# A change to a kernel

A Trainium2 kernel in raw Bass. Each change is traced through the code before it is run; then its result is given, and at the end why.

## The inputs

From the reference program:

~~~python
kernel_name = 'mk_lm_tower_d1_tok_ids1024_r4_34e422'
~~~

The reference program's inputs, by name, type and shape:

~~~text
x: int32 [16, 128]
L0_tok_level_emb: float32 [32, 256]
L0_attn_Wq: float32 [256, 256]
L0_attn_bq: float32 [256]
L0_attn_Wk: float32 [256, 64]
L0_attn_bk: float32 [64]
L0_attn_Wv: float32 [256, 64]
L0_attn_bv: float32 [64]
L0_attn_Wo: float32 [256, 256]
L0_attn_bo: float32 [256]
L0_ffn_W1: float32 [1024, 256]
L0_ffn_b1: float32 [1024]
L0_ffn_W2: float32 [256, 1024]
L0_ffn_b2: float32 [256]
~~~

## The kernel

This version passes the check below. Parts that the changes do not touch are left out, as marked.

~~~python
from contextlib import ExitStack
import concourse.bass as bass
from concourse import mybir
F32 = mybir.dt.float32
F32R = mybir.dt.float32r
BF16 = mybir.dt.bfloat16
I32 = mybir.dt.int32
ALU = mybir.AluOpType
ACT = mybir.ActivationFunctionType
AX_X = mybir.AxisListType.X
P = 128
OPEN_TOKENS = (40, 91, 123)
CLOSE_TOKENS = (41, 93, 125)
EMB_SCALE = 0.15
EPS = 1e-5
ABSENT = -1e30
def level_tower(nc, x, emb, Wq, bq, Wk, bk, Wv, bv, Wo, bo, W1, b1, W2, b2, out):
    B, S = x.shape
    L, D = emb.shape
    KVD = Wk.shape[1]
    HD = 16
    KV = KVD // HD
    G = D // HD // KV
    F = W1.shape[0]
    KC = D // P
    FC = F // P
    BG = P // L
    NG = B // BG
    HALF = NG // 2
    H2 = G // 2
    GB = BG * KV
    RH = HALF * P
    VW = KVD + KV
# ... lines 34 to 36 left out
    with ctx:
        def sb(name, shape, dt=F32):
            return ctx.enter_context(nc.sbuf_tensor(name, shape, dt))
        def sem(name):
            return ctx.enter_context(nc.semaphore(name))
        pswt = [ctx.enter_context(nc.psum_tensor(f"pswt{i}", [P, 512], F32)) for i in range(2)]
        psmisc = [ctx.enter_context(nc.psum_tensor(f"psmisc{i}", [P, 512], F32)) for i in range(2)]
        psg = [ctx.enter_context(nc.psum_tensor(f"psg{i}", [P, 512], F32)) for i in range(NG)]
        tok3 = sb("tok3", [3 * B, S], I32)
        emb1 = sb("emb1", [L, D])
        emb4 = sb("emb4", [P, D])
        wq = sb("wq", [P, KC, D])
        wqh = sb("wqh", [P, KC, 2, P])
        wk1 = sb("wk1", [P, KC, KVD])
        wk = sb("wk", [P, KC, 2, KVD])
        bkc = sb("bkc", [P, 1])
        bq2 = sb("bq2", [2, P])
        wv = sb("wv", [P, KC, KVD])
        bvr = sb("bvr", [1, KVD])
        wo = sb("wo", [P, H2, D])
        bo_bc = sb("bo_bc", [P, D])
        b2_bc = sb("b2_bc", [P, D])
        b1c = sb("b1c", [P, FC])
# ... lines 60 to 66 stand in the diff
        seld = sb("seld", [3 * B, B], BF16)
        sele = sb("sele", [B, P], BF16)
        seln = sb("seln", [P, B], BF16)
        two = sb("two", [2, 2 * L])
        above = sb("above", [B, P])
        gone = sb("gone", [P, P], BF16)
        ones16 = sb("ones16", [B, P], BF16)
        bm = sb("bm", [P, BG])
        km = sb("km", [P, KV])
# ... lines 76 to 82 stand in the diff
        jlev = sb("jlev", [P, P], I32)
        jseq = sb("jseq", [B, P], I32)
        opc = sb("opc", [3 * B, 2])
# ... lines 86 to 88 left out
        rep = sb("rep", [P, P], BF16)
        mhalf = sb("mhalf", [P, 1])
        opened = sb("opened", [3 * B, S])
# ... lines 92 to 98 stand in the diff
        cb = sb("cb", [P, NG, BG], BF16)
        cpos = sb("cpos", [P, B])
        st1 = sb("st1", [L, 6])
        mv1 = sb("mv1", [L, 2])
        ve1 = sb("ve1", [L, 1])
        rs1 = sb("rs1", [L, 1])
        xn1 = sb("xn1", [L, D])
        xT1 = sb("xT1", [P, KC, L])
        xT4 = sb("xT4", [P, KC, BG, L])
# ... lines 108 to 111 left out
        vo = sb("vo", [P, VW])
        voc = sb("voc", [P, B, VW])
        eb = sb("eb", [P, D])
        pmx = sb("pmx", [P, 2, P])
        pmT = sb("pmT", [P, 2, P])
        top = sb("top", [P, 2, P])
        mhi = sb("mhi", [P, P], F32R)
        ms = sb("ms", [P, P], F32R)
        et = sb("et", [P, NG, BG, P])
        rec = sb("rec", [P, NG, GB])
        cn = sb("cn", [P, NG, BG * KVD])
        cT = sb("cT", [P, NG, H2, BG, L])
        hq = sb("hq", [P, NG, D])
        hb = sb("hb", [P, NG, D])
        st2 = sb("st2", [P, NG, 6])
        mv2 = sb("mv2", [P, NG, 2])
        ve2 = sb("ve2", [P, NG])
        rs2 = sb("rs2", [P, NG])
        mr2 = sb("mr2", [P, NG])
# ... lines 131 to 142 stand in the diff
        NH = 2 * FC
        hr = sb("hr", [P, NHR, RH])
        hh = sb("hh", [P, NH, RH], F32R)
        hl = sb("hl", [P, NH, RH], F32R)
        fin = sb("fin", [P, NG, D])
        osb = aw[:].rearrange("p w n -> p (w n)").rearrange("p (g b d) -> p g b d", g=NG, b=BG)
        d_tok, d_emb, d_emb4, d_wq, d_wk, d_wv, d_bq, d_bk, d_bv = (sem("d_" + n) for n in "tok emb emb4 wq wk wv bq bk bv".split())
        d_bo, d_b1, d_b2 = (sem("d_" + n) for n in "bo b1 b2".split())
        d_w1 = [sem(f"d_w1_{i}") for i in range(2)]
        d_w2 = [sem(f"d_w2_{i}") for i in range(2)]
# ... lines 153 to 155 left out
        c_iota = sem("c_iota")
        c_misc = sem("c_misc")
        c_pnum = sem("c_pnum")
        c_ident = sem("c_ident")
# ... lines 160 to 166 left out
        c_sel = sem("c_sel")
        c_bm = sem("c_bm")
        c_mod = sem("c_mod")
        c_rep = sem("c_rep")
# ... lines 171 to 173 left out
        c_row = sem("c_row")
# ... lines 175 to 183 left out
        v_code = sem("v_code")
        v_endx = sem("v_endx")
        p_ends = sem("p_ends")
        v_top = sem("v_top")
# ... lines 188 to 191 left out
        v_cpos = sem("v_cpos")
# ... lines 193 to 195 left out
        g_rs1 = sem("g_rs1")
        v_xn1 = sem("v_xn1")
        p_xT1 = sem("p_xT1")
# ... lines 199 to 205 stand in the diff
        v_ktm = sem("v_ktm")
        v_khi = sem("v_khi")
        v_klo = sem("v_klo")
        a_qhi = sem("a_qhi")
# ... lines 210 to 216 stand in the diff
        a_pmT = sem("a_pmT")
        p_max = sem("p_max")
        a_mhi = sem("a_mhi")
        v_ms = sem("v_ms")
# ... lines 221 to 234 left out
        g_mr2 = sem("g_mr2")
        a_xn2 = sem("a_xn2")
        p_xT2 = sem("p_xT2")
# ... lines 238 to 250 stand in the diff
        v_hh = sem("v_hh")
        v_hl = sem("v_hl")
        p_acc = sem("p_acc")
# ... lines 254 to 260 left out
        def rounded_by_dve(n):
            return sum(m in ROUND_ON_VECTOR for m in range(n + 1))
        block = ctx.enter_context(nc.Block())
# ... lines 264 to 271 stand in the diff
        def _(sp):
            sp.dma_start(emb1[:], emb).then_inc(d_emb, 16)
            sp.dma_start(wk1[:], Wk.rearrange("(c p) n -> p c n", p=P)).then_inc(d_wk, 16)
            sp.dma_start(wq[:], Wq.rearrange("(c p) n -> p c n", p=P)).then_inc(d_wq, 16)
            sp.dma_start(bkc[:], bk.unsqueeze(0).unsqueeze(2).to_broadcast([2, KVD, 1])).then_inc(d_bk, 16)
            sp.dma_start(bq2[:], bq.rearrange("(k a e d) -> a e k d", k=KV, a=2, e=2)).then_inc(d_bq, 16)
            sp.dma_start(wv[:], Wv.rearrange("(c p) n -> p c n", p=P)).then_inc(d_wv, 16)
            sp.dma_start(bvr[:], bv.unsqueeze(0)).then_inc(d_bv, 16)
            for i in range(2):
                c = slice(i * FC // 2, (i + 1) * FC // 2)
                sp.dma_start(w1[:, c, :], w1_rows[:, c, :]).then_inc(d_w1[i], 16)
            for i in range(2):
                sp.dma_start(w2[:, i, :], w2_rows[:, i, :]).then_inc(d_w2[i], 16)
# ... lines 285 to 287 left out
            sp.dma_start(emb4[:], emb.unsqueeze(0).to_broadcast([BG, L, D])).then_inc(d_emb4, 16)
            sp.dma_start(bo_bc[:], bo.unsqueeze(0).to_broadcast([P, D])).then_inc(d_bo, 16)
            sp.dma_start(b1c[:], b1.rearrange("(p j) -> p j", j=FC)).then_inc(d_b1, 16)
            sp.dma_start(b2_bc[:], b2.unsqueeze(0).to_broadcast([P, D])).then_inc(d_b2, 16)
# ... lines 292 to 300 left out
            sp.wait_ge(d_out, 16 * 2 * NG)
        @block.gpsimd
        def _(pool):
            nc.gpsimd.iota(pidx[:], pattern=[[0, 1]], base=0, channel_multiplier=1).then_inc(c_iota, 1)
            nc.gpsimd.iota(ridx[:], pattern=[[-1, P]], base=P, channel_multiplier=1).then_inc(c_iota, 1)
            nc.gpsimd.iota(jdx[:], pattern=[[1, GB]], base=0, channel_multiplier=0).then_inc(c_iota, 1)
# ... lines 307 to 309 left out
            nc.gpsimd.memset(clip[:].rearrange("b (s e) -> b s e", e=2)[:, :, 0:1], float(1 - L)).then_inc(c_clip, 1)
            nc.gpsimd.iota(jseq[:], pattern=[[BG, NG], [0, 2], [1, BG], [0, KV]], base=0, channel_multiplier=0).then_inc(c_iota, 1)
            nc.gpsimd.iota(jlev[:], pattern=[[0, KV], [1, L]], base=0, channel_multiplier=0).then_inc(c_iota, 1)
            nc.gpsimd.memset(ones[:], 1.0).then_inc(c_ones, 1)
# ... lines 314 to 316 left out
            for i in range(2):
                nc.gpsimd.memset(reset[:, i].rearrange("p (k l) -> p k l", l=L)[:, :, i:i + 1], ABSENT).then_inc(c_reset, 1)
            pool.wait_ge(v_ve1, 1)
            pool.wait_ge(c_misc, 1)
# ... lines 321 to 338 stand in the diff
                c = slice(h * HALF, (h + 1) * HALF)
                pool.wait_ge(v_ve2, (h + 1) * HALF)
                nc.gpsimd.tensor_tensor(rs2[:, c], ve2[:, c], mhalf[:].to_broadcast([P, HALF]), ALU.pow).then_inc(g_rs2, 1)
                pool.wait_ge(g_rs2, h + 1)
                for g in gs:
                    nc.gpsimd.tensor_scalar(mr2[:, g:g + 1], mv2[:, g, 0:1], rs2[:, g:g + 1], -1.0, ALU.mult, ALU.mult).then_inc(g_mr2, 1)
                for g in gs:
                    nc.gpsimd.tensor_tensor(hb[:, g, :], hq[:, g, :], b2_bc[:], ALU.add).then_inc(g_hb, 1)
        @block.scalar
        def _(act):
            act.dma_start(tok3[:], x.unsqueeze(0).to_broadcast([3, B, S])).then_inc(d_tok, 16)
            act.wait_ge(v_warm, 2)
            nc.scalar.activation(tiny[0:1, 1:2], tiny[0:1, 0:1], ACT.Exp).then_inc(a_table, 1)
            def q_columns(k):
                return (wqh[:, k].rearrange("p a (e k d) -> p (a e) k d", e=2, k=KV),
                        wq[:, k, :].rearrange("p (k h d) -> p h k d", k=KV, h=G))
            act.wait_ge(d_wk, 16)
            nc.scalar.activation(wk[:], wk1[:].unsqueeze(2).to_broadcast([P, KC, 2, KVD]), ACT.Copy).then_inc(a_wk, 1)
            act.wait_ge(d_wq, 16)
            for k in range(KC):
                nc.scalar.activation(*q_columns(k), ACT.Copy).then_inc(a_wqh, 1)
            act.wait_ge(p_xT1, 1)
            nc.scalar.activation(xT1[:].rearrange("p k l -> p (k l)"), psmisc[0][:, 0:KC * L], ACT.Copy).then_inc(a_xT1, 1)
            def query_hi(i):
                act.wait_ge(p_q, 1)
                c = slice(64 * i, 64 * i + 64)
                nc.scalar.activation(qs[c, :].rearrange("p (a e l) -> p a e l", a=2, e=2)[:, :, i, :],
                                     psg[3][c, 0:2 * L].rearrange("p (a l) -> p a l", a=2), ACT.Copy).then_inc(a_qhi, 1)
            def prefix_out():
                act.wait_ge(p_pmT, 1)
                nc.scalar.activation(pmT[:].rearrange("p v n -> p (v n)"), psmisc[0][:, 0:2 * P], ACT.Copy).then_inc(a_pmT, 1)
# ... lines 370 to 387 stand in the diff
            def ctx_out(g):
                act.wait_ge(p_cT, g + 1)
                nc.scalar.activation(cT[:, g].rearrange("p e b l -> p (e b l)"), psg[g][:, 0:D], ACT.Copy).then_inc(a_cT, 1)
# ... lines 391 to 393 left out
            def x_hi(g):
                act.wait_ge(p_xT2, g + 1)
                nc.scalar.activation(xhi[:, :, g, :], psg[g][:, 0:KC * P].rearrange("p (k n) -> p k n", k=KC),
                                     ACT.Copy).then_inc(a_xhi, 1)
            def hidden(h, j):
                n = h * FC + j
# ... lines 400 to 404 left out
                nc.scalar.activation(hr[:, n % NHR, :], pswt[n % 2][:, 0:RH], ACT.Relu, bias=b1c[:, j:j + 1]).then_inc(a_hr, 1)
                if n not in ROUND_ON_VECTOR:
                    nc.scalar.activation(hh[:, n, :], pswt[n % 2][:, 0:RH], ACT.Relu, bias=b1c[:, j:j + 1]).then_inc(a_hh, 1)
            def result(g):
                for b in range(2):
                    act.wait_ge(p_out, g * BG + b + 1)
                    ins = nc.scalar.activation(osb[:, g, b, :], out_banks(g)[b][:, 0:D], ACT.Copy)
# ... lines 412 to 443 stand in the diff
            hidden(0, 5)
            norm_rows(2)
# ... lines 446 to 455 stand in the diff
            hidden(1, 3)
            result(0)
            hidden(1, 4)
# ... lines 459 to 465 left out
        def _(dve):
# ... lines 467 to 469 left out
            V.memset(opc[:, 0:1], float(OPEN_TOKENS[2])).then_inc(c_opc, 1)
            V.memset(opc[:, 1:2], float(CLOSE_TOKENS[2])).then_inc(c_opc, 1)
# ... lines 472 to 474 left out
            V.memset(opc[0:2 * B, 0:1], float(OPEN_TOKENS[1])).then_inc(c_opc, 1)
            V.memset(opc[0:2 * B, 1:2], float(CLOSE_TOKENS[1])).then_inc(c_opc, 1)
            dve.wait_ge(c_iota, 1)
            V.tensor_scalar(pint[:, 0:1], pidx[:], L - 1, None, ALU.bitwise_and).then_inc(c_mod, 1)
            V.tensor_scalar(pint[:, 1:2], pidx[:], 4, KV - 1, ALU.logical_shift_right, ALU.bitwise_and).then_inc(c_mod, 1)
            V.tensor_scalar(pint[:, 2:3], pidx[:], 5, None, ALU.logical_shift_right).then_inc(c_mod, 1)
            V.tensor_scalar(pint[:, 3:4], pidx[:], GB - 1, None, ALU.bitwise_and).then_inc(c_mod, 1)
            dve.wait_ge(c_opc, 4)
            V.memset(opc[0:B, 0:1], float(OPEN_TOKENS[0])).then_inc(c_opc, 1)
            V.memset(opc[0:B, 1:2], float(CLOSE_TOKENS[0])).then_inc(c_opc, 1)
            dve.wait_ge(c_mod, 4)
            V.tensor_copy(pnum[:], pint[:]).then_inc(c_pnum, 1)
            dve.wait_ge(c_iota, 2)
            V.tensor_scalar(identf[:], ridx[:], float(P), None, ALU.is_equal).then_inc(c_ident, 1)
            dve.wait_ge(c_pnum, 1)
            dve.wait_ge(c_iota, 3)
            V.tensor_scalar(seld[:], jdx[0:3 * B, :], pnum[0:3 * B, 3:4], None, ALU.is_equal).then_inc(c_seld, 1)
            V.tensor_scalar(two[:].rearrange("p (a l) -> p a l", a=2), jdx[0:2, 0:2].unsqueeze(2).to_broadcast([2, 2, L]),
                            pnum[0:2, 0:1], None, ALU.is_equal).then_inc(c_two, 1)
# ... lines 494 to 500 stand in the diff
            dve.wait_ge(d_tok, 16)
            dve.wait_ge(c_opc, 6)
            V.tensor_scalar(opened[:], tok3[:], opc[:, 0:1], None, ALU.is_equal).then_inc(v_cmp, 1)
# ... lines 504 to 507 left out
            V.scalar_tensor_tensor(drop[:].rearrange("b (s e) -> b s e", e=2)[:, :, 0], tok3[:], opc[:, 1:2], opened[:],
                                   ALU.is_equal, ALU.subtract).then_inc(v_drop, 1)
            dve.wait_ge(v_mv1, 1)
            V.tensor_scalar(ve1[:], mv1[:, 1:2], EPS / EMB_SCALE ** 2, None, ALU.add).then_inc(v_ve1, 1)
            V.tensor_scalar(selb[:].rearrange("p (n l) -> p n l", l=L), jdx[0:B, :].unsqueeze(2).to_broadcast([B, GB, L]),
                            pnum[0:B, 0:1], None, ALU.is_equal).then_inc(c_selb, 1)
            dve.wait_ge(c_iota, 4)
            V.tensor_scalar(sele[:], jseq[:], pnum[0:B, 0:1], None, ALU.is_equal).then_inc(c_sele, 1)
            def norm_table():
                dve.wait_ge(g_rs1, 1)
                V.tensor_scalar(xn1[:], emb1[:], mv1[:, 0:1], rs1[:, 0:1], ALU.subtract, ALU.mult).then_inc(v_xn1, 1)
            levels = lev[:].rearrange("b (s e) -> b s e", e=2)[:, :, 1]
            def level_scan():
                dve.wait_ge(p_drop, 1)
                dve.wait_ge(c_clip, 2)
                V.tensor_tensor_scan(lev[:], pswt[1][0:B, 0:2 * S], clip[:], 0.0, ALU.subtract, ALU.max).then_inc(v_lev, 1)
            def level_ends():
                dve.wait_ge(v_lev, 1)
                V.tensor_reduce(ends[:, 0:1], levels, AX_X, ALU.max).then_inc(v_ends, 1)
# ... lines 527 to 540 stand in the diff
                V.tensor_scalar(above[:], jlev[0:B, :], ends[:, 0:1], None, ALU.is_gt).then_inc(v_above, 1)
                dve.wait_ge(v_above, 1)
                dve.wait_ge(v_zero, 2)
                V.scalar_tensor_tensor(gone[0:B, :], jlev[0:B, :], ends[:, 1:2], above[:], ALU.is_lt, ALU.add).then_inc(v_gone, 1)
            def key_blocks():
# ... lines 546 to 548 left out
                V.scalar_tensor_tensor(ktm[:].rearrange("p (k l) -> p k l", k=KV),
                                       psmisc[1][:, 0:L].unsqueeze(1).to_broadcast([P, KV, L]), bkc[:, 0:1],
                                       km[:].unsqueeze(2).to_broadcast([P, KV, L]), ALU.add, ALU.mult).then_inc(v_ktm, 1)
# ... lines 552 to 554 left out
            def key_lo():
                dve.wait_ge(v_khi, 1)
                V.tensor_tensor(klo[:], ktm[:], khi[:].bitcast(F32), ALU.subtract).then_inc(v_klo, 1)
            def query_lo(i):
                c = slice(64 * i, 64 * i + 64)
                o = slice(64 - 64 * i, P - 64 * i)
                dve.wait_ge(a_qhi, i + 1)
                V.tensor_tensor(qs[o, :].rearrange("p (a e l) -> p a e l", a=2, e=2)[:, :, i, :],
                                psg[3][c, 0:2 * L].rearrange("p (a l) -> p a l", a=2),
                                qs[c, :].bitcast(F32).rearrange("p (a e l) -> p a e l", a=2, e=2)[:, :, i, :],
                                ALU.subtract).then_inc(v_qlo, 1)
            def level_onehot(i):
                dve.wait_ge(p_lev, 1)
                V.tensor_scalar(oh[:, 2 * i:2 * i + 2, :].rearrange("p g s -> p (g s)"), pswt[0][:, 256 * i:256 * (i + 1)], pnum[:, 0:1],
                                None, ALU.is_equal).then_inc(v_oh, 1)
            def level_counts(i):
                dve.wait_ge(v_oh, i + 1)
                V.tensor_reduce(cnt[:, 2 * i:2 * i + 2], oh[:, 2 * i:2 * i + 2, :].bitcast(F32), AX_X, ALU.add).then_inc(v_cnt, 1)
            def count_blocks():
# ... lines 574 to 592 stand in the diff
                V.tensor_tensor(vo[:, 0:KVD].rearrange("p (k d) -> p k d", k=KV),
                                pswt[0][:, 0:KVD].rearrange("p (k d) -> p k d", k=KV),
# ... lines 595 to 620 stand in the diff
                V.reciprocal(rec[:, g, :].rearrange("p (b k) -> p b k", b=BG), src[:, :, KVD:VW]).then_inc(v_rec, 1)
            def normalise(g):
                src = psg[g][:, 0:BG * VW].rearrange("p (b v) -> p b v", b=BG)
                dve.wait_ge(v_rec, g + 1)
                V.tensor_tensor(cn[:, g, :].rearrange("p (b k d) -> p b k d", b=BG, k=KV),
                                src[:, :, 0:KVD].rearrange("p b (k d) -> p b k d", k=KV),
                                rec[:, g, :].rearrange("p (b k) -> p b k", b=BG).unsqueeze(3).to_broadcast([P, BG, KV, HD]),
                                ALU.mult).then_inc(v_cn, 1)
            def table_bias():
                dve.wait_ge(d_bo, 16)
                dve.wait_ge(d_emb4, 16)
                V.scalar_tensor_tensor(eb[:], emb4[:], EMB_SCALE, bo_bc[:], ALU.mult, ALU.add).then_inc(v_eb, 1)
            def add_table(g):
# ... lines 634 to 636 left out
                V.tensor_tensor(hq[:, g, :], psg[g][:, 0:D], eb[:], ALU.add).then_inc(v_hq, 1)
# ... lines 638 to 643 left out
            def variance_eps(g):
                dve.wait_ge(v_mv2, g + 1)
                V.tensor_scalar(ve2[:, g:g + 1], mv2[:, g, 1:2], EPS, None, ALU.add).then_inc(v_ve2, 1)
            def x_lo(g):
                dve.wait_ge(a_xhi, g + 1)
                V.tensor_tensor(xlo[:, :, g, :], psg[g][:, 0:KC * P].rearrange("p (k n) -> p k n", k=KC),
                                xhi[:, :, g, :].bitcast(F32), ALU.subtract).then_inc(v_xlo, 1)
            def hidden_lo(h, j):
                n = h * FC + j
# ... lines 653 to 658 left out
                V.tensor_tensor(hl[:, n, :], hr[:, n % NHR, :], hh[:, n, :].bitcast(F32), ALU.subtract).then_inc(v_hl, 1)
            def final(g):
                dve.wait_ge(p_acc, g + 1)
                dve.wait_ge(g_hb, g + 1)
                V.tensor_tensor(fin[:, g, :], psmisc[g % 2][:, 0:D], hb[:, g, :], ALU.add).then_inc(v_fin, 1)
            def result(g):
                for b in range(2, BG):
                    dve.wait_ge(p_out, g * BG + b + 1)
                    ins = V.tensor_copy(osb[:, g, b, :], out_banks(g)[b][:, 0:D])
# ... lines 668 to 673 stand in the diff
            key_blocks()
            key_hi()
            query_lo(0)
            key_lo()
            query_lo(1)
            gone_levels()
# ... lines 680 to 695 stand in the diff
            inverse_sums(0)
            normalise(0)
            inverse_sums(1)
            normalise(1)
            ternary(0, 2)
# ... lines 701 to 709 left out
            ternary(0, 3)
            inverse_sums(2)
            normalise(2)
            x_lo(0)
# ... lines 714 to 721 stand in the diff
            ternary(1, 2)
            ternary(1, 3)
            add_table(2)
# ... lines 725 to 758 left out
        def _(pe):
            mm = nc.tensor.matmul
# ... lines 761 to 766 left out
            def drops():
                pe.wait_ge(v_drop, 1)
                pe.wait_ge(c_seld, 1)
                mm(pswt[1][0:B, 0:2 * S], seld[:], drop[:], start=True, stop=True).then_inc(p_drop, 1)
            def table_t():
                pe.wait_ge(v_xn1, 1)
                pe.wait_ge(c_ident, 1)
                for k in range(KC):
                    ins = nc.tensor.transpose(psmisc[0][:, k * L:(k + 1) * L], xn1[:, k * P:(k + 1) * P], identf[0:L, 0:L])
                ins.then_inc(p_xT1, 1)
            def levels_out():
# ... lines 778 to 780 left out
                for g in range(NG):
                    ins = mm(pswt[0][:, g * S:(g + 1) * S], selb[:, g * P:(g + 1) * P], levels, start=True, stop=True)
                ins.then_inc(p_lev, 1)
            def keys():
                pe.wait_ge(a_xT1, 1)
                pe.wait_ge(a_wk, 1)
                for k in range(KC):
                    ins = mm(psmisc[1][:, 0:L], wk[:, k].rearrange("p r n -> p (r n)"), xT1[:, k, :], start=(k == 0), stop=(k == KC - 1))
                ins.then_inc(p_k, 1)
            def query_bias():
                pe.wait_ge(c_two, 1)
                pe.wait_ge(d_bq, 16)
                mm(psg[3][:, 0:2 * L], bq2[:], two[:], start=True, stop=False, skip_group_check=True)
            def queries():
                pe.wait_ge(a_xT1, 1)
                pe.wait_ge(a_wqh, KC)
                for a in range(2):
                    for k in range(KC):
                        ins = mm(psg[3][:, a * L:(a + 1) * L], wqh[:, k, a, :], xT1[:, k, :], start=False, stop=(k == KC - 1),
# ... lines 800 to 806 stand in the diff
                pe.wait_ge(v_oh, 2)
                pe.wait_ge(d_bv, 16)
                mm(pswt[0][:, 0:KVD], ones[0:1, :], bvr[:], start=True, stop=False)
                pe.wait_ge(d_wv, 16)
                pe.wait_ge(g_xT4, 1)
                for k in range(KC):
                    mm(pswt[0][:, 0:KVD], xT4[:, k].rearrange("p b l -> p (b l)"), wv[:, k, :], start=False, stop=(k == KC - 1))
            def counts():
                pe.wait_ge(v_cb, 1)
                pe.wait_ge(c_rep, 1)
                mm(pswt[0][:, KVD:KVD + B], rep[:], cb[:].rearrange("p g b -> p (g b)"), start=True, stop=True).then_inc(p_cnt, 1)
            def scores():
                pe.wait_ge(v_klo, 1)
                pe.wait_ge(v_qlo, 2)
                mm(psmisc[1][:, 0:P], qs[:], khi[:], start=True, stop=False)
                mm(psmisc[1][:, 0:P], qs[:], klo[:], start=False, stop=True).then_inc(p_s, 1)
            def prefix_t():
                for i in range(2):
                    pe.wait_ge(v_pmx, i + 1)
                    ins = nc.tensor.transpose(psmisc[0][:, i * P:(i + 1) * P], pmx[:, i, :], identf[:])
# ... lines 827 to 838 stand in the diff
                    pe.wait_ge(c_seln, 1)
                    pe.wait_ge(v_gone, 1)
                mm(psg[g][:, :], gone[:], seln[:, g * BG:(g + 1) * BG].unsqueeze(2).to_broadcast([P, BG, P]), start=False, stop=True)
            def less_max():
                pe.wait_ge(v_ms, 1)
                pe.wait_ge(c_sel, 1)
                for b in range(BG):
                    for g in range(NG):
                        q = slice(L * g, L * (g + 1))
                        ins = mm(psg[g][:, b * P:(b + 1) * P], sel[q, b * P:(b + 1) * P], ms[q, :], start=False, stop=True,
# ... lines 849 to 855 stand in the diff
                ins.then_inc(p_ctx, 1)
            def context_t(g):
                pe.wait_ge(v_cn, g + 1)
                dst = psg[g][:, 0:D].rearrange("p (e b l) -> p b e l", e=H2, b=BG)
                for b in range(BG):
                    for a in range(2):
                        q = slice(64 * a, 64 * a + 64)
                        ins = mm(dst[q, b], cn[q, g, b * KVD:(b + 1) * KVD], identf[q, q], start=True, stop=True)
                ins.then_inc(p_cT, 1)
            def out_proj(g):
# ... lines 866 to 869 left out
                for e in range(H2):
                    ins = mm(psg[g][:, 0:D], cT[:, g, e].rearrange("p b l -> p (b l)"), wo[:, e, :], start=(e == 0), stop=(e == H2 - 1))
                ins.then_inc(p_wo, 1)
            def rows_t(g):
                pe.wait_ge(a_xn2, g + 1)
                for k in range(KC):
# ... lines 876 to 919 stand in the diff
                    pe.wait_ge(a_hr, n - 1)
                    if n - 2 not in ROUND_ON_VECTOR:
                        pe.wait_ge(a_hh, rounded_by_act(n - 2))
                for m, part in enumerate((xhi, xlo)):
                    for k in range(KC):
                        ins = mm(pswt[n % 2][:, 0:RH], w1T[:, j, k, :], part[:, k, HALF * h:HALF * (h + 1), :].rearrange("p g n -> p (g n)"),
                                 start=(m == 0 and k == 0), stop=(m == 1 and k == KC - 1))
                ins.then_inc(p_f1, 1)
            def ffn2(j, g):
                n = g // HALF * FC + j
                r = g % HALF
                pe.wait_ge(v_hl, n + 1)
                if j == 0 and g == 1:
# ... lines 933 to 940 stand in the diff
                if j == FC - 1:
                    ins.then_inc(p_acc, 1)
# ... lines 943 to 949 stand in the diff
                    pe.wait_ge(a_hh, rounded_by_act(NH - 1))
                for b in range(BG):
                    if g == NG - 1 and b == 3:
                        pe.wait_ge(a_out, g)
                    elif 1 <= g < NG - 1 and b % 2 == 0:
                        pe.wait_ge((a_out, v_out)[b // 2], g)
                    q = slice(L * b, L * (b + 1))
                    mm(out_banks(g)[b][:, 0:D], oh[q, g, :].bitcast(F32), fin[q, g, :], start=True, stop=True).then_inc(p_out, 1)
            pe.wait_ge(v_warm, 1)
            warm_up(8, psg[0])
            drops()
            table_t()
            query_bias()
            queries()
# ... lines 964 to 993 stand in the diff
            abs_total(1)
            out_proj(2)
# ... lines 996 to 1007 stand in the diff
            ffn1(0, 5)
            ffn2(1, 1)
            rows_t(2)
# ... lines 1011 to 1072 left out
~~~

## The check

Each version is built for the chip and then run in the instruction-level simulator with its race detector on. The run must end, and the outputs must be finite and agree with the reference within bounds. A version can fail by a data race, a semaphore race, a deadlock, NaN or inf, wrong values, a read of memory that it has not written, or a refusal by the build. The simulator fills memory that was never written with NaN and refuses most reads of bytes that still belong to an earlier tile. The race detector takes semaphore waits and drains, with what follows from them, as order. Queue order serves between TensorE's matmuls and transposes, except in the row-tile case below; on another engine it does not order a compute instruction's write after an earlier compute instruction's read, whatever the distance. It also counts as data races, when nothing orders them, two engines on one PSUM bank and 32-partition quadrant, reads included; two matmuls from different row tiles of one tiling mode into one bank and quadrant; and two Pool instructions in which different Q7 cores both read or both write the same 16 partitions, the cores being counted from each operand's start partition. A wait on an engine's compute instruction covers its earlier compute instructions. Most reads of SBUF or PSUM bytes last written under another tensor's name are refused, padding included.

## Change 1, to the kernel above

~~~diff
--- before.py
+++ after.py
@@ -60,7 +60,6 @@
         w1 = sb("w1", [P, FC, D])
         w2 = sb("w2", [P, KC, F])
         identf = sb("identf", [P, P])
-        ident2 = sb("ident2", [P, P], BF16)
         ones = sb("ones", [P, P])
         sel = sb("sel", [P, 512], F32R)
         selb = sb("selb", [B, 512], BF16)
@@ -76,7 +75,6 @@
         pidx = sb("pidx", [P, 1], I32)
         pint = sb("pint", [P, 4], I32)
         pnum = sb("pnum", [P, 4])
-        pm64 = sb("pm64", [P, 1])
         lowrow = sb("lowrow", [P, 1])
         ridx = sb("ridx", [P, P], I32)
         jdx = sb("jdx", [P, GB], I32)
@@ -92,7 +90,7 @@
         drop = sb("drop", [3 * B, 2 * S], BF16)
         clip = sb("clip", [B, 2 * S])
         lev = sb("lev", [B, 2 * S], BF16)
-        ends = sb("ends", [B, 4])
+        ends = sb("ends", [B, 5])
         endx = sb("endx", [B, 2, P], BF16)
         oh = sb("oh", [P, NG, S], F32R)
         cnt = sb("cnt", [P, NG])
@@ -131,12 +129,11 @@
         xn2 = sb("xn2", [P, NG, D])
         xhi = sb("xhi", [P, KC, NG, P], F32R)
         xlo = sb("xlo", [P, KC, NG, P], F32R)
-        asum = sb("asum", [P, 4])
-        gam = sb("gam", [P, 4])
+        asum = sb("asum", [P, 2, FC // 2])
+        gam = sb("gam", [P, 2])
         thr = sb("thr", [P, 2])
         aw = sb("aw", [P, 2, 2048])
         sg = sb("sg", [P, 2, 2048], BF16)
-        tern = sb("tern", [P, 2, 2048], BF16)
         w1T = sb("w1T", [P, FC, KC, P], F32R)
         w2T = sb("w2T", [P, FC, D], F32R)
         NHR = 4
@@ -199,7 +196,7 @@
         a_xT1 = sem("a_xT1")
         a_wk = sem("a_wk")
         a_wqh = sem("a_wqh")
-        g_sgn = sem("g_sgn")
+        a_sgn = sem("a_sgn")
         g_xT4 = sem("g_xT4")
         p_k = sem("p_k")
         p_q = sem("p_q")
@@ -210,7 +207,7 @@
         v_qlo = sem("v_qlo")
         v_vo = sem("v_vo")
         v_eb = sem("v_eb")
-        g_voc = sem("g_voc")
+        v_voc = sem("v_voc")
         p_s = sem("p_s")
         v_pmx = sem("v_pmx")
         p_pmT = sem("p_pmT")
@@ -238,13 +235,11 @@
         a_xhi = sem("a_xhi")
         v_xlo = sem("v_xlo")
         a_abs = sem("a_abs")
-        v_sgn = sem("v_sgn")
         p_gam = [sem(f"p_gam{i}") for i in range(2)]
         v_part = sem("v_part")
         v_thr = sem("v_thr")
         v_tern = sem("v_tern")
-        p_wt = sem("p_wt")
-        a_wt = sem("a_wt")
+        p_raw = sem("p_raw")
         p_f1 = sem("p_f1")
         a_hr = sem("a_hr")
         a_hh = sem("a_hh")
@@ -264,8 +259,8 @@
         w1_rows = W1.rearrange("(p j) d -> p j d", j=FC)
         w2_rows = W2.rearrange("(c p) f -> p c f", p=P)
         wo_rows = Wo.rearrange("(k a e d) n -> a e k d n", k=KV, a=2, e=H2)
-        def halves(w, i):
-            return w1[:, i * FC // 2:(i + 1) * FC // 2, :].rearrange("p j d -> p (j d)") if w == 0 else w2[:, i, :]
+        def raw_bank(u):
+            return (psg[1], psg[2], psmisc[0], pswt[1], psmisc[0], pswt[1], pswt[0], psmisc[0])[u]
         def out_banks(g):
             return psg if g < NG - 1 else [pswt[0], pswt[1], psmisc[0], psg[0]]
         @block.sync
@@ -321,18 +316,6 @@
             nc.gpsimd.tensor_tensor(rs1[:], ve1[:], mhalf[0:L, :], ALU.pow).then_inc(g_rs1, 1)
             pool.wait_ge(a_xT1, 1)
             nc.gpsimd.tensor_copy(xT4[:], xT1[:].unsqueeze(2).to_broadcast([P, KC, BG, L])).then_inc(g_xT4, 1)
-            pool.wait_ge(c_pnum, 1)
-            nc.gpsimd.tensor_scalar(rep[:], jlev[:], pnum[:, 0:1], None, ALU.is_equal).then_inc(c_rep, 1)
-            nc.gpsimd.tensor_scalar(sel[:].rearrange("p (n l) -> p n l", l=L), jdx[:].unsqueeze(2).to_broadcast([P, GB, L]),
-                                    pnum[:, 3:4], -1.0, ALU.is_equal, ALU.mult).then_inc(c_sel, 1)
-            pool.wait_ge(d_w1[0], 16)
-            nc.gpsimd.tensor_scalar(sg[:, 0, 0:1024], halves(0, 0), 0.0, 0.5, ALU.is_ge, ALU.subtract).then_inc(g_sgn, 1)
-            pool.wait_ge(v_vo, 2)
-            pool.wait_ge(v_cpos, 1)
-            for g in range(NG):
-                bs = slice(g * BG, (g + 1) * BG)
-                nc.gpsimd.tensor_tensor(voc[:, bs, :], vo[:].unsqueeze(1).to_broadcast([P, BG, VW]),
-                                        cpos[:, bs].unsqueeze(2).to_broadcast([P, BG, VW]), ALU.mult).then_inc(g_voc, 1)
             pool.wait_ge(d_b2, 16)
             for h in range(NG // HALF):
                 gs = range(h * HALF, (h + 1) * HALF)
@@ -370,18 +353,14 @@
             def max_hi():
                 act.wait_ge(p_max, 1)
                 nc.scalar.activation(mhi[:], psmisc[1][:, 0:P], ACT.Copy).then_inc(a_mhi, 1)
-            def magnitudes(w, i):
-                act.wait_ge((d_w1, d_w2)[w][i], 16)
-                nc.scalar.activation(aw[:, w, i * 1024:(i + 1) * 1024], halves(w, i), ACT.Abs,
-                                     accum_out=asum[:, 2 * w + i:2 * w + i + 1]).then_inc(a_abs, 1)
-            def weights_out(u):
-                act.wait_ge(p_wt, u + 1)
-                src = (pswt, psg)[u // 4][u % 2][:, :]
-                j = 2 * (u % 4)
-                if u < 4:
-                    nc.scalar.activation(w1T[:, j:j + 2, :, :].rearrange("p j k f -> p (j k f)"), src, ACT.Copy).then_inc(a_wt, 1)
-                else:
-                    nc.scalar.activation(w2T[:, j:j + 2, :].rearrange("p j d -> p (j d)"), src, ACT.Copy).then_inc(a_wt, 1)
+            def magnitudes(u):
+                act.wait_ge(p_raw, u + 1)
+                w, i = divmod(u, FC // 2)
+                nc.scalar.activation(aw[:, w, 512 * i:512 * i + 512], raw_bank(u)[:, :], ACT.Abs, accum_out=asum[:, w, i:i + 1]).then_inc(a_abs, 1)
+            def signs(u):
+                act.wait_ge(p_raw, u + 1)
+                w, i = divmod(u, FC // 2)
+                nc.scalar.activation(sg[:, w, 512 * i:512 * i + 512], raw_bank(u)[:, :], ACT.Sign).then_inc(a_sgn, 1)
             def exps(g):
                 act.wait_ge(p_et, 1)
                 nc.scalar.activation(et[:, g].rearrange("p b n -> p (b n)"), psg[g][:, :], ACT.Exp).then_inc(a_exp, 1)
@@ -412,32 +391,38 @@
                 ins.then_inc(a_out, 1)
             query_hi(0)
             query_hi(1)
-            magnitudes(0, 0)
+            magnitudes(0)
+            signs(0)
+            magnitudes(1)
+            signs(1)
             prefix_out()
             max_hi()
-            magnitudes(0, 1)
+            magnitudes(2)
+            signs(2)
+            magnitudes(3)
+            signs(3)
             exps(0)
             exps(1)
             exps(2)
             ctx_out(0)
             exps(3)
             ctx_out(1)
-            weights_out(0)
-            weights_out(1)
-            magnitudes(1, 0)
-            ctx_out(2)
-            weights_out(2)
+            magnitudes(4)
+            signs(4)
+            magnitudes(5)
+            signs(5)
+            magnitudes(6)
+            signs(6)
             norm_rows(0)
             norm_rows(1)
             x_hi(0)
             x_hi(1)
-            weights_out(3)
+            ctx_out(2)
             ctx_out(3)
-            magnitudes(1, 1)
+            magnitudes(7)
+            signs(7)
             hidden(0, 0)
             hidden(0, 1)
-            weights_out(4)
-            weights_out(5)
             hidden(0, 2)
             hidden(0, 3)
             hidden(0, 4)
@@ -446,10 +431,8 @@
             norm_rows(3)
             x_hi(2)
             x_hi(3)
-            weights_out(6)
             hidden(0, 6)
             hidden(0, 7)
-            weights_out(7)
             hidden(1, 0)
             hidden(1, 1)
             hidden(1, 2)
@@ -494,7 +477,6 @@
             V.tensor_scalar(seln[:], jdx[:], pnum[:, 0:1], ABSENT, ALU.is_equal, ALU.mult).then_inc(c_seln, 1)
             V.tensor_scalar(km[:], jdx[:, 0:KV], pnum[:, 1:2], SCALE, ALU.is_equal, ALU.mult).then_inc(c_bm, 1)
             V.tensor_scalar(bm[:], jdx[:, 0:KV], pnum[:, 2:3], None, ALU.is_equal).then_inc(c_bm, 1)
-            V.tensor_scalar(pm64[:], pnum[:, 0:1], -64.0, None, ALU.add).then_inc(c_row, 1)
             V.tensor_scalar(lowrow[:], pnum[:, 0:1], GB - 0.5, -1.0, ALU.is_gt, ALU.mult).then_inc(c_row, 1)
             dve.wait_ge(d_emb, 16)
             V.bn_stats(st1[:], emb1[:]).then_inc(v_st1, 1)
@@ -527,14 +509,15 @@
                 V.tensor_reduce(ends[:, 1:2], levels, AX_X, ALU.min).then_inc(v_ends, 1)
             def end_codes():
                 dve.wait_ge(v_ends, 2)
-                for i in range(2):
-                    V.scalar_tensor_tensor(ends[:, 2 + i:3 + i], ends[:, 1:2], (64.0, -64.0)[i], ends[:, 0:1],
-                                           ALU.mult, ALU.add).then_inc(v_code, 1)
+                V.tensor_scalar(ends[:, 4:5], ends[:, 0:1], 64.0, None, ALU.add).then_inc(v_code, 1)
+                V.scalar_tensor_tensor(ends[:, 2:3], ends[:, 1:2], 64.0, ends[:, 0:1], ALU.mult, ALU.add).then_inc(v_code, 1)
+                dve.wait_ge(v_code, 1)
+                V.scalar_tensor_tensor(ends[:, 3:4], ends[:, 1:2], -64.0, ends[:, 4:5], ALU.mult, ALU.add).then_inc(v_code, 1)
             def end_columns():
                 dve.wait_ge(c_sele, 1)
-                for i in range(2):
-                    dve.wait_ge(v_code, i + 1)
-                    V.tensor_scalar(endx[:, i, :], sele[:], ends[:, 2 + i:3 + i], None, ALU.mult).then_inc(v_endx, 1)
+                dve.wait_ge(v_code, 3)
+                V.tensor_tensor(endx[:], sele[:].unsqueeze(1).to_broadcast([B, 2, P]), ends[:, 2:4].unsqueeze(2).to_broadcast([B, 2, P]),
+                                ALU.mult).then_inc(v_endx, 1)
             def gone_levels():
                 dve.wait_ge(v_ends, 2)
                 dve.wait_ge(c_iota, 5)
@@ -574,19 +557,22 @@
                 dve.wait_ge(v_cnt, 2)
                 V.tensor_tensor(cb[:], cnt[:].unsqueeze(2).to_broadcast([P, NG, BG]),
                                 bm[:].unsqueeze(1).to_broadcast([P, NG, BG]), ALU.mult).then_inc(v_cb, 1)
-            def top_onehot(i):
+            def top_onehot():
                 dve.wait_ge(p_ends, 1)
-                dve.wait_ge(c_row, 1)
-                V.scalar_tensor_tensor(top[:, i, :].rearrange("p (n k) -> p n k", k=KV),
-                                       pswt[1][:, i * P:(i + 1) * P].rearrange("p (n k) -> p n k", k=KV),
-                                       pnum[:, 0:1] if i == 0 else pm64[:, 0:1], bm[:].unsqueeze(1).to_broadcast([P, P // KV, KV]),
+                V.scalar_tensor_tensor(top[:].rearrange("p i (n k) -> p (i n) k", k=KV),
+                                       pswt[1][:, 0:2 * P].rearrange("p (n k) -> p n k", k=KV),
+                                       pnum[:, 0:1], bm[:].unsqueeze(1).to_broadcast([P, 2 * P // KV, KV]),
                                        ALU.is_equal, ALU.mult).then_inc(v_top, 1)
             def prefix_max(i):
                 dve.wait_ge(p_s, 1)
                 dve.wait_ge(c_reset, 3)
                 V.tensor_tensor_scan(pmx[:, i, :], reset[:, i, :], psmisc[1][:, 0:P], ABSENT, ALU.add, ALU.max).then_inc(v_pmx, 1)
-            def identities():
-                V.tensor_scalar(ident2[:], ridx[:], float(P), 2.0, ALU.is_equal, ALU.mult).then_inc(c_ident, 1)
+            def replicas():
+                dve.wait_ge(c_iota, 5)
+                V.tensor_scalar(rep[:], jlev[:], pnum[:, 0:1], None, ALU.is_equal).then_inc(c_rep, 1)
+            def selections():
+                V.tensor_scalar(sel[:].rearrange("p (n l) -> p n l", l=L), jdx[:].unsqueeze(2).to_broadcast([P, GB, L]),
+                                pnum[:, 3:4], -1.0, ALU.is_equal, ALU.mult).then_inc(c_sel, 1)
             def values():
                 dve.wait_ge(p_cnt, 1)
                 V.tensor_copy(cpos[:], pswt[0][:, KVD:KVD + B]).then_inc(v_cpos, 1)
@@ -595,26 +581,27 @@
                                 bm[:].unsqueeze(2).to_broadcast([P, KV, HD]), ALU.mult).then_inc(v_vo, 1)
                 V.tensor_copy(vo[:, KVD:VW], bm[:]).then_inc(v_vo, 1)
             def max_parts():
-                dve.wait_ge(c_row, 2)
+                dve.wait_ge(c_row, 1)
                 dve.wait_ge(a_mhi, 1)
                 V.scalar_tensor_tensor(ms[:], mhi[:].bitcast(F32), lowrow[:, 0:1], psmisc[1][:, 0:P], ALU.mult, ALU.add).then_inc(v_ms, 1)
-            def signs(w, i):
-                dve.wait_ge((d_w1, d_w2)[w][i], 16)
-                V.tensor_scalar(sg[:, w, i * 1024:(i + 1) * 1024], halves(w, i), 0.0, 0.5, ALU.is_ge, ALU.subtract).then_inc(v_sgn, 1)
+            def counted_values(g):
+                bs = slice(g * BG, (g + 1) * BG)
+                if g == 0:
+                    dve.wait_ge(v_vo, 2)
+                    dve.wait_ge(v_cpos, 1)
+                V.tensor_tensor(voc[:, bs, :], vo[:].unsqueeze(1).to_broadcast([P, BG, VW]),
+                                cpos[:, bs].unsqueeze(2).to_broadcast([P, BG, VW]), ALU.mult).then_inc(v_voc, 1)
             def threshold(w):
                 dve.wait_ge(p_gam[w], 1)
-                V.tensor_scalar(gam[:, 2 * w:2 * w + 2], (pswt, psmisc)[w][1][:, 500:502], 0.5 / (D * F), 0.25 * EPS,
-                                ALU.mult, ALU.add).then_inc(v_part, 1)
+                V.tensor_reduce(gam[:, w:w + 1], psmisc[1][:, 496 + 4 * w:500 + 4 * w], AX_X, ALU.add).then_inc(v_part, 1)
                 dve.wait_ge(v_part, w + 1)
-                V.tensor_tensor(thr[:, w:w + 1], gam[:, 2 * w:2 * w + 1], gam[:, 2 * w + 1:2 * w + 2], ALU.add).then_inc(v_thr, 1)
-            def ternary(w, q):
+                V.tensor_scalar(thr[:, w:w + 1], gam[:, w:w + 1], 0.5 / (D * F), 0.5 * EPS, ALU.mult, ALU.add).then_inc(v_thr, 1)
+            def ternary(w, i):
                 dve.wait_ge(v_thr, w + 1)
-                if w == 0 and q < 2:
-                    dve.wait_ge(g_sgn, 1)
-                else:
-                    dve.wait_ge(v_sgn, 2 * w + q // 2)
-                c = slice(512 * q, 512 * q + 512)
-                V.scalar_tensor_tensor(tern[:, w, c], aw[:, w, c], thr[:, w:w + 1], sg[:, w, c], ALU.is_gt, ALU.mult).then_inc(v_tern, 1)
+                dve.wait_ge(a_sgn, w * (FC // 2) + i + 1)
+                c = slice(512 * i, 512 * i + 512)
+                dst = w1T[:, 2 * i:2 * i + 2].rearrange("p j k f -> p (j k f)") if w == 0 else w2T[:, 2 * i:2 * i + 2].rearrange("p j d -> p (j d)")
+                V.scalar_tensor_tensor(dst, aw[:, w, c], thr[:, w:w + 1], sg[:, w, c], ALU.is_gt, ALU.mult).then_inc(v_tern, 1)
             def inverse_sums(g):
                 dve.wait_ge(p_ctx, g + 1)
                 src = psg[g][:, 0:BG * VW].rearrange("p (b v) -> p b v", b=BG)
@@ -668,6 +655,8 @@
                 ins.then_inc(v_out, 1)
             norm_table()
             level_scan()
+            replicas()
+            selections()
             level_ends()
             end_codes()
             end_columns()
@@ -680,16 +669,17 @@
             level_onehot(0)
             prefix_max(0)
             prefix_max(1)
-            top_onehot(0)
-            top_onehot(1)
+            top_onehot()
             level_onehot(1)
             level_counts(0)
             level_counts(1)
             count_blocks()
-            signs(0, 1)
             max_parts()
             values()
-            identities()
+            counted_values(0)
+            counted_values(1)
+            counted_values(2)
+            counted_values(3)
             threshold(0)
             ternary(0, 0)
             ternary(0, 1)
@@ -714,8 +704,6 @@
             x_lo(1)
             inverse_sums(3)
             normalise(3)
-            signs(1, 0)
-            signs(1, 1)
             threshold(1)
             ternary(1, 0)
             ternary(1, 1)
@@ -800,7 +788,7 @@
                                  skip_group_check=True)
                 ins.then_inc(p_q, 1)
             def level_ends():
-                pe.wait_ge(v_endx, 2)
+                pe.wait_ge(v_endx, 1)
                 pe.wait_ge(c_ones, 2)
                 mm(pswt[1][:, 0:2 * P], ones16[:], endx[:].rearrange("p i n -> p (i n)"), start=True, stop=True).then_inc(p_ends, 1)
             def values():
@@ -827,12 +815,15 @@
                 ins.then_inc(p_pmT, 1)
             def maxima():
                 pe.wait_ge(a_pmT, 1)
-                pe.wait_ge(v_top, 2)
+                pe.wait_ge(v_top, 1)
                 for i in range(2):
                     ins = mm(psmisc[1][:, 0:P], top[:, i, :], pmT[:, i, :], start=(i == 0), stop=(i == 1))
                 ins.then_inc(p_max, 1)
             def scores_t(g):
                 rhs = qs[:].unsqueeze(1).to_broadcast([P, BG, P])
+                if g == 1 or g == 2:
+                    pe.wait_ge(a_abs, g)
+                    pe.wait_ge(a_sgn, g)
                 mm(psg[g][:, :], khi[:], rhs, start=True, stop=False)
                 mm(psg[g][:, :], klo[:], rhs, start=False, stop=False)
                 if g == 0:
@@ -849,7 +840,7 @@
                                  skip_group_check=True)
                 ins.then_inc(p_et, 1)
             def context(g):
-                pe.wait_ge(g_voc, g + 1)
+                pe.wait_ge(v_voc, g + 1)
                 pe.wait_ge(a_exp, g + 1)
                 for b in range(BG):
                     ins = mm(psg[g][:, b * VW:(b + 1) * VW], et[:, g, b, :], voc[:, g * BG + b, :], start=True, stop=True)
@@ -876,44 +867,49 @@
                     ins = nc.tensor.transpose(psg[g][:, k * P:(k + 1) * P], xn2[:, g, k * P:(k + 1) * P], identf[:])
                 ins.then_inc(p_xT2, 1)
             def abs_total(w):
-                pe.wait_ge(a_abs, 2 * (w + 1))
+                pe.wait_ge(a_abs, (w + 1) * (FC // 2))
                 if w == 0:
-                    pe.wait_ge(v_top, 2)
+                    pe.wait_ge(v_ms, 1)
                 else:
-                    pe.wait_ge(v_ms, 1)
-                mm((pswt, psmisc)[w][1][:, 500:502], ones[:], asum[:, 2 * w:2 * w + 2], start=True, stop=True).then_inc(p_gam[w], 1)
-            def weights_t(u):
-                w, i = divmod(u, 4)
-                if w == 0:
-                    pe.wait_ge(v_tern, i + 1)
-                    if u == 0:
-                        pe.wait_ge(c_ident, 2)
-                        pe.wait_ge(v_vo, 1)
-                    if u == 1:
-                        pe.wait_ge(v_thr, 1)
-                    if u >= 2:
-                        pe.wait_ge(a_wt, u - 1)
-                elif i < 2:
-                    pe.wait_ge(v_tern, 8)
-                    pe.wait_ge(v_xlo, i + 1)
-                else:
-                    pe.wait_ge(a_wt, u - 1)
+                    pe.wait_ge(v_thr, 1)
+                mm(psmisc[1][:, 496 + 4 * w:500 + 4 * w], ones[:], asum[:, w, :], start=True, stop=True).then_inc(p_gam[w], 1)
+            def raw_t(u):
+                w, i = divmod(u, FC // 2)
+                if u == 0:
+                    pe.wait_ge(c_ident, 1)
+                if u % 2 == 0 and w == 0:
+                    pe.wait_ge(d_w1[u // 2], 16)
+                if u == 2:
+                    pe.wait_ge(a_pmT, 1)
+                elif u == 3:
+                    pe.wait_ge(v_top, 1)
+                elif u == 4:
+                    pe.wait_ge(d_w2[0], 16)
+                    pe.wait_ge(d_w2[1], 16)
+                    pe.wait_ge(a_abs, 3)
+                    pe.wait_ge(a_sgn, 3)
+                elif u == 5:
+                    pe.wait_ge(a_abs, 4)
+                    pe.wait_ge(a_sgn, 4)
+                elif u == 6:
+                    pe.wait_ge(v_cpos, 1)
+                    pe.wait_ge(v_vo, 1)
+                elif u == 7:
+                    pe.wait_ge(a_abs, 5)
+                    pe.wait_ge(a_sgn, 5)
                 for jj in range(2):
                     for k in range(KC):
                         j = 2 * i + jj
-                        if w == 0:
-                            src = tern[:, 0, j * D + k * P:j * D + (k + 1) * P]
-                        else:
-                            src = tern[:, 1, k * F:(k + 1) * F].rearrange("p (f j) -> p j f", j=FC)[:, j]
-                        ins = mm((pswt, psg)[w][u % 2][:, (jj * KC + k) * P:(jj * KC + k + 1) * P], src, ident2[:],
-                                 start=True, stop=True)
-                ins.then_inc(p_wt, 1)
+                        src = w1[:, j, k * P:(k + 1) * P] if w == 0 else w2[:, k, :].rearrange("p (f j) -> p j f", j=FC)[:, j]
+                        ins = nc.tensor.transpose(raw_bank(u)[:, (jj * KC + k) * P:(jj * KC + k + 1) * P], src, identf[:])
+                ins.then_inc(p_raw, 1)
             def ffn1(h, j):
                 n = h * FC + j
                 if n < 2:
-                    pe.wait_ge(a_wt, 3 + n)
-                elif n == 2:
-                    pe.wait_ge(a_wt, 4)
+                    pe.wait_ge(a_abs, 7 - n)
+                    pe.wait_ge(a_sgn, 7 - n)
+                if h == 0 and j % 2 == 0:
+                    pe.wait_ge(v_tern, j // 2 + 1)
                 if j == 0:
                     pe.wait_ge(v_xlo, HALF * (h + 1))
                 if n >= 2:
@@ -933,8 +929,11 @@
                     pe.wait_ge(v_thr, 2)
                 if j == 0 and g >= HALF:
                     pe.wait_ge(v_fin, g - HALF + 1)
+                if j == 0 and g == 0:
+                    pe.wait_ge(a_abs, 8)
+                    pe.wait_ge(a_sgn, 8)
                 if g < HALF and j % 2 == 0:
-                    pe.wait_ge(a_wt, 5 + j // 2)
+                    pe.wait_ge(v_tern, FC // 2 + j // 2 + 1)
                 for m, part in enumerate((hh, hl)):
                     ins = mm(psmisc[r][:, 0:D], part[:, n, r * P:(r + 1) * P], w2T[:, j, :],
                              start=(j == 0 and m == 0), stop=(j == FC - 1 and m == 1))
@@ -943,7 +942,6 @@
             def spread(g):
                 pe.wait_ge(v_fin, g + 1)
                 if g == 0:
-                    pe.wait_ge(a_wt, 8)
                     pe.wait_ge(v_xlo, NG)
                 if g == NG - 1:
                     pe.wait_ge(a_hr, NH)
@@ -964,30 +962,34 @@
             keys()
             levels_out()
             level_ends()
+            raw_t(0)
+            raw_t(1)
             scores()
             scores_t(0)
-            scores_t(1)
             prefix_t()
             values()
+            scores_t(1)
+            maxima()
+            raw_t(3)
+            counts()
             scores_t(2)
-            maxima()
             scores_t(3)
-            counts()
+            raw_t(2)
             less_max()
             abs_total(0)
             context(0)
             context(1)
-            weights_t(0)
+            raw_t(4)
+            raw_t(5)
             context_t(0)
             context_t(1)
             out_proj(0)
-            weights_t(1)
+            raw_t(6)
             out_proj(1)
             context(2)
             context(3)
-            weights_t(2)
+            raw_t(7)
             context_t(2)
-            weights_t(3)
             rows_t(0)
             rows_t(1)
             context_t(3)
@@ -996,12 +998,8 @@
             out_proj(3)
             ffn1(0, 0)
             ffn1(0, 1)
-            weights_t(4)
-            weights_t(5)
             ffn1(0, 2)
             ffn1(0, 3)
-            weights_t(6)
-            weights_t(7)
             ffn1(0, 4)
             ffn2(0, 0)
             ffn2(0, 1)
~~~

### Trace

1. The hunks in order.
- Allocations: `ident2`, `pm64` and `tern` go; `ends` grows to 5 columns; `asum` becomes `[P, 2, FC // 2]`; `gam` becomes `[P, 2]`.
- Semaphores: `g_sgn`, `g_voc`, `v_sgn`, `p_wt`, `a_wt` go; `a_sgn`, `v_voc`, `p_raw` arrive.
- `raw_bank(u)` maps u = 0..7 to psg[1], psg[2], psmisc[0], pswt[1], psmisc[0], pswt[1], pswt[0], psmisc[0].
- Pool loses `rep`, `sel`, the first signs and `voc`; these move to DVE, the signs to ACT.
- ACT: `magnitudes(u)` and `signs(u)` read the raw bank after `p_raw`; the weight evacuations go.
- DVE: end codes, `top_onehot`, `threshold` and `ternary` are rewritten; `ternary` writes `w1T`/`w2T` directly.
- PE: `raw_t(u)` transposes raw weights; waits in `scores_t`, `abs_total`, `ffn1`, `ffn2` and `spread` change; the call order is new.

2. Sizes. `sg` chunks of 512 with four per weight give FC = 8. `raw_t` fills (2·KC)·128 = 512 columns, so KC = 2 and D = 256. `w1` is [128, 8, 256], loaded in two DMAs: `d_w1[0]` covers j = 0..3, `d_w1[1]` covers j = 4..7.

3. End codes. `ends[:, 3]` is now max + 64 − 64·min, compared with `pnum`; before, max − 64·min was compared with p − 64. The test is the same, shifted. The last code waits `v_code` 1, whose first increment is the `ends[:, 4:5]` write; DVE also increments it in later instructions, but these follow on one engine, so 1 can only mean the first. `end_columns` waits 3. `v_endx` has one increment and PE waits 1. This closes.

4. `top_onehot` writes both halves in one instruction; `v_top` reaches 1, and `maxima` and `raw_t(3)` wait 1. `c_row` loses one increment and `max_parts` waits 1. `bm` and `pnum` are read there as in `count_blocks`. Nothing dangles.

5. Moved work. `replicas` waits `c_iota` 5 for `jlev`; gone_levels uses the same count. `selections` reads `jdx` and `pnum`, behind the DVE waits `c_iota` 3 and `c_pnum` 1. `counted_values(0)` waits `v_vo` 2 and `v_cpos` 1, and `context(g)` waits `v_voc` g+1. These close.

6. Now `raw_t` by hand, in PE's printed order: `raw_t(0)`, `raw_t(1)`, scores, scores_t(0), prefix_t, values, scores_t(1), maxima, `raw_t(3)`, counts, scores_t(2), scores_t(3), `raw_t(2)`, less_max. Third and second are swapped. The increment is `ins.then_inc(p_raw, 1)` with no index, so the counts are: 1 after u = 0, 2 after u = 1, 3 after u = 3, 4 after u = 2.

7. Does ACT follow that order? It runs magnitudes(0), signs(0), magnitudes(1), signs(1), prefix_out, max_hi, magnitudes(2), signs(2), magnitudes(3). `magnitudes(2)` does `act.wait_ge(p_raw, u + 1)`, which is 3. That value is met by `raw_t(3)`, which wrote pswt[1]. Then ACT reads `raw_bank(2)` = psmisc[0] while PE has still to run counts, scores_t(2), scores_t(3) and then `raw_t(2)`, which writes psmisc[0].

8. Could some other wait order the two? ACT's earlier wait is `p_max` 1 in `max_hi`; maxima comes before `raw_t(3)`, so it says nothing of `raw_t(2)`. On the PE side, `raw_t(2)` waits `d_w1[1]` and `a_pmT` 1; `a_pmT` comes from `prefix_out`, before `magnitudes(2)`. scores_t(2) waits `a_abs` 2 and `a_sgn` 2, met by u = 0 and 1. So ACT's read and PE's write of one bank are unordered in both directions. If ACT goes first it reads a bank in which `prefix_t` has left the transposed prefix maxima in columns 0:256 and nothing has written columns 256:512, a read the simulator refuses; either way nothing orders two engines on one bank and quadrant, which the Trainium skill's PSUM page says two engines may not share at once.

9. Operand arrival of `raw_t(3)`. The load wait is `if u % 2 == 0 and w == 0: pe.wait_ge(d_w1[u // 2], 16)`; for u = 3 it is skipped. With u = 2 issued later, the only `w1` wait PE has made is `d_w1[0]`. `raw_t(3)` has i = 3 and reads `w1[:, 6]` and `w1[:, 7]`, which `d_w1[1]` covers. Does another engine's wait reach `d_w1[1]` first? The old ACT `magnitudes(0, 1)` and DVE `signs(0, 1)` waited on it, and both are removed. `values` waits `d_wv`, an earlier DMA on SP. The Trainium skill's DMA page states that completion is not FIFO per issuing engine, and the SP loads PE has waited for by then were all issued before this one, so their completion does not imply its own. The matmul's read of `w1` therefore races the DMA write. This is met in PE's stream at `raw_t(3)`, earlier than the psmisc[0] conflict. If the bytes had not landed they would still be NaN fill, but the load is queued early and maxima lies behind a long chain, so probably they have landed and the detector reports the missing order.

10. Remaining bank reuse. `scores_t(1)` and `(2)` wait ACT's two reads of psg[1] and psg[2]. `raw_t(4)` waits `a_abs` 3 and `a_sgn` 3 for psmisc[0]; `raw_t(5)` waits 4 for pswt[1]; `raw_t(6)` waits `v_cpos` 1 and `v_vo` 1 for pswt[0]; `raw_t(7)` waits 5. `ffn1(0,0)` waits 7 and `ffn1(0,1)` is then covered; `ffn2(0,0)` waits 8. These hold.

11. Totals and ternaries. `abs_total(0)` waits `a_abs` 4 and `v_ms` 1, so psmisc[1]'s reader `max_parts` has ended. `threshold(0)` reads columns 496:500; `abs_total(1)` waits `v_thr` 1 and `a_abs` 8. `ternary` waits `a_sgn` w·4 + i + 1; `ffn1(0, j)` waits `v_tern` j/2 + 1 and `ffn2` waits 5..8. Sign ±1 replaces ±0.5 doubled by `ident2`, so the values agree; a zero weight fails `is_gt` anyway.

12. Deadlock? magnitudes(3) needs `p_raw` 4, and `raw_t(2)` needs only `a_pmT` and a DMA. `abs_total(0)` needs `a_abs` 4 afterwards. magnitudes(6) needs `raw_t(6)`, behind `out_proj(0)`, whose `ctx_out(0)` is earlier on ACT. `ctx_out(2)` moved after x_hi(1), while context_t(2) precedes rows_t(0) on PE; no cycle appears in the printed lines.

13. Weighing. Two faults come from issuing u = 3 before u = 2: `raw_t(3)` reads `w1[:, 6:8]` with no wait on `d_w1[1]`, and `magnitudes(2)` reads psmisc[0] on a `p_raw` count that `raw_t(3)` supplies. Both are unordered on every schedule. Wrong values or an unwritten read would be consequences of timing, ranked below. The forecast is a data race.

Verdict before the run: it fails with a data race (chance of passing: 3 in 100).

### Result

The version failed with a data race.

~~~text
RaceCondition: Single-core race (core 0)
READ(w1) without proper synchronization with prior op WRITE(w1) that updates d_w1_1 to 16, but this READ only waited on d_w1_1 >= 0. The prior op is SDMA packets on HWDGE queue of SP (qSPDynamicHW) engines 0,1,2,3,4,5,6,7,8,9,10,11,12,13,14,15 (#8 on engine 0).
Prior Instruction I-60 :  SP DMACopy out=[dt.float32@w1_set+1024:[[2048, 128], [1, 1024]]] in=[dt.float32@in_L0_ffn_W1_dram_set+1024:[[2048, 128], [1, 1024]]] queue=qSPDynamicHW mode=Copy oob_is_err=True cce_op=AluOpType.bypass single_packet=False ant_dge_precooked=True  update:S[d_w1_1]+=16
Current Instruction I-648 :  PE Matmult wait:S[v_top]>=1 out=[dt.float32@pswt1_set:[[512, 128], [1, 128]]] in=[dt.float32@identf_set:[[128, 128], [1, 128]], dt.float32@w1_set+1536:[[2048, 128], [1, 128]]] start_tensor_calc=True stop_tensor_calc=True is_transpose=True tile_size=(128, 128) tile_position=(0, 0) 
~~~

## Trying a fix

Step 9 found this: I-648 is the first transpose of `raw_t(3)`, reading w1 at offset 1536 (`w1[:, 6]`), while I-60 is the second load, `d_w1_1`; PE waited on it for 0. `raw_t(2)`, which holds that wait, must be issued first.

~~~diff
--- before.py
+++ after.py
@@ -971,9 +971,9 @@
             scores_t(1)
             maxima()
-            raw_t(3)
+            raw_t(2)
             counts()
             scores_t(2)
             scores_t(3)
-            raw_t(2)
+            raw_t(3)
             less_max()
             abs_total(0)
~~~

With `raw_t(2)` first, its wait on `d_w1[1]` covers both transposes, and `p_raw` 3 and 4 again mean psmisc[0] and pswt[1], as `magnitudes` assumes. Both banks are free: maxima already waits `a_pmT` and `v_top`. Both calls precede `abs_total(0)`, so no cycle appears. What remains is a fault hidden behind this one, perhaps in left-out lines; the later bank waits recount correctly. Chance of passing: 91 in 100.

The patched version passed the check.

The pass bears out the order 2, 3: the race on w1 is gone and no second fault shows; the patched version was not run on a chip. The swap cures the fault, and also the psmisc[0] conflict of steps 7 and 8, without adding a wait. It gives up only the early issue of `raw_t(3)`; the rest of the change stands. The two edits form one swap and were not run apart. No other printed place needs mending.

## Why change 1 failed

The deciding rule is on the Trainium skill's DMA page: data has landed only once the full semaphore count arrives, and completion is not FIFO per issuing engine. Before the change PE transposed `tern`, behind `v_tern`, and ACT and DVE waited on the load themselves. A chip has no such order either, so stale weights are possible there; likely rare, because the load is issued early (not run).

The trace in hindsight. Step 9 decided it. Step 8's conflict on psmisc[0] follows from the code but is not named by the message; the patched version lacks it, since calls and ACT reads both run 2, 3.
Step 10 holds: `pe.wait_ge(a_abs, 7 - n)` gives 7 for n = 0, which frees pswt[0] after u = 6, and 6 for n = 1, which frees pswt[1] after u = 5 and which the wait for 7 already covers. Step 4 is wrong in one detail: `count_blocks` reads `bm` but not `pnum`; `level_onehot` is the neighbour that reads `pnum`. Nothing in the verdict hangs on it.
Step 12 rested on partly omitted lines. The first run does not settle it, but the patched version ran to the end, so with the calls in order 2, 3 there is no deadlock.

To carry over. When calls that share a DMA wait are added or reordered, and the wait is issued by only one of them, check that each call still follows the wait for the bytes it reads, and that counted increments still match the consumer's order.
